# A change to a kernel

A Trainium2 kernel in raw Bass for eight cores. Each change is traced through the code before it is run; then its result is given, and at the end why.

## The inputs

From the reference program:

~~~python
kernel_name = 'mk_adaln_d1_jaxref_1024_45a2c3'
~~~

The reference program's inputs, by name, type and shape, before any split over the cores:

~~~text
L0_attn_X: float32 [8, 2048, 1024]
L0_attn_Wq: float32 [1024, 1024]
L0_attn_Wk: float32 [1024, 1024]
L0_attn_Wv: float32 [1024, 1024]
L0_attn_W_G: float32 [1024, 1024]
L0_attn_W_O: float32 [1024, 1024]
L0_ffn_W1: float32 [1024, 4096]
L0_ffn_b1: float32 [4096]
L0_ffn_quantum_phases: float32 [4096]
L0_ffn_quantum_weights_real: float32 [4096]
L0_ffn_quantum_weights_imag: float32 [4096]
L0_ffn_W2: float32 [4096, 1024]
L0_ffn_b2: float32 [1024]
L0_c: float32 [8, 1024]
L0_wmod: float32 [1024, 6144]
~~~

## The kernel

This version passes the check below. Parts that the changes do not touch are left out, as marked.

~~~python
import numpy as np
import ml_dtypes
from contextlib import ExitStack
import concourse.bass as bass
import concourse.mybir as mybir
from concourse.bass_utils import run_bass_kernel_spmd
F32 = mybir.dt.float32
BF16 = mybir.dt.bfloat16
AF = mybir.ActivationFunctionType
ALU = mybir.AluOpType
AX = mybir.AxisListType
S, D, H, DH = 2048, 1024, 8, 128
DFF = 4096
NT = 4
NHEAD = NT * H
MAGIC = 12582912.0
PI_HI = float(np.float32(3.140625))
PI_LO = float(np.float32(np.pi - 3.140625))
GAMMAS = 1.0 - np.exp2(-5.0 - np.arange(8, dtype=np.float64))
GAMMA_C = [float(g ** 128) for g in GAMMAS]
def host_constants():
    cst = {}
    cst["id_bf"] = np.eye(128, dtype=np.float32).astype(ml_dtypes.bfloat16)
    n = np.arange(128, dtype=np.float64)
    keep = (n[None, :] >= n[:, None])
    cst["keep"] = keep.astype(np.float32)
    cst["cols"] = np.concatenate(
        [np.stack([GAMMAS[h] ** (-n) for h in range(8)], axis=1),
         np.full((128, 1), 1e-5),
         np.stack([1e-6 * 128.0 * GAMMAS[h] ** (-2.0 * n) for h in range(8)], axis=1)],
        axis=1).astype(np.float32)
    return cst
STREAM = [("ca", dk) for dk in range(8)] + [("sa", dk) for dk in range(8)]
N_EARLY = len(STREAM)
STREAM += [("x", 4 + i) for i in range(12)]
N_X = len(STREAM)
STREAM += [("x2", i) for i in range(16)]
ITEM = {key: i for i, key in enumerate(STREAM)}
MODSEG = {"sa": 0, "ca": 1, "ga": 2, "sb": 3, "cb": 4, "gb": 5}
COLUMN = {key: i for i, key in enumerate([(nm, k) for nm in ("ga", "sb", "cb", "gb") for k in range(8)])}
def stream_table():
    slot, nth, behind = [], [], {}
    count, last = [0] * 8, [None] * 8
    for i in range(len(STREAM)):
        s = i % 8 if i < N_EARLY else (i - N_EARLY) % 4 if i < N_X + 8 else (i - N_X) % 2
        slot.append(s)
        nth.append(count[s])
        if last[s] is not None:
            behind[i] = last[s]
        count[s] += 1
        last[s] = i
    return slot, nth, behind
def row_slot_table():
    place = {}
    for k in range(8):
        place[("ga", k)] = k
        place[("wo", k)] = k if k < 4 else k + 4
    for nm in ("sb", "cb"):
        for k in range(8):
            place[(nm, k)] = (0, 1, 8, 9)[k % 4]
    for k in range(8):
        place[("gb", k)] = (2, 3, 0, 1)[k % 4]
    table, count = {}, [0] * 12
    for key, slot in place.items():
        table[key] = (slot, count[slot])
        count[slot] += 1
    return table
WO_ORDER = (4, 5, 0, 1, 2, 3, 6, 7)
def vg_kind(t, j):
    first, second = ("g", "v") if t == 0 else ("v", "g")
    return (first if j < 8 else second), (j % 8) // 4, j % 4
HT_STEP = [[], [], [], [], [], [], [0, 1, 2], [3, 4, 5, 6, 7]]
MOD_STEP = [[], [], [0], [1], [2, 3], [4], [5, 6], [7]]
def bank_table():
    order = [("hT", 0, dk) for dk in range(8)] + [("vg", 0, j) for j in range(16)]
    first = len(order)
    for t in range(NT):
        for j in range(16 if t > 0 else 0):
            order.append(("vg", t, j))
        for s in range(8):
            n = 8 * t + s
            order.append(("q", n))
            order.append(("k", n))
            if t > 0:
                order.append(("wo", t - 1, s))
            if t == 0:
                order += [("hT", 1, dk) for dk in HT_STEP[s]]
    for fk in range(32):
        order.append(("w1", 0, fk))
        if 10 <= fk < 18:
            order.append(("wo", 3, fk - 10))
    wide = order.index(("wo", 3, 7)) + 1
    for t in range(NT):
        if t > 0:
            order += [("w1", t, fk) for fk in range(32)]
        if t == 0:
            order += [("w2", 0, m) for m in range(8)]
        else:
            for m in range(8):
                order.append(("w2", t, m))
    table, count = {}, [0] * 8
    for i, key in enumerate(order):
        b = i % 8 if i < first else (i - first) % 3 if i < wide else (i - wide + 3) % 8
        table[key] = (b, count[b])
        count[b] += 1
    return table, order
def build_program():
    nc = bass.Bass("TRN2", target_bir_lowering=False)
    X_h = nc.dram_tensor("L0_attn_X", [S, D], F32, kind="ExternalInput").ap()
    Wq_h = nc.dram_tensor("Wq_by_head", [D, D], F32, kind="ExternalInput").ap()
    Wk_h = nc.dram_tensor("Wk_by_head", [D, D], F32, kind="ExternalInput").ap()
    Wv_h = nc.dram_tensor("L0_attn_Wv", [D, D], F32, kind="ExternalInput").ap()
    Wg_h = nc.dram_tensor("L0_attn_W_G", [D, D], F32, kind="ExternalInput").ap()
    Wo_h = nc.dram_tensor("L0_attn_W_O", [D, D], F32, kind="ExternalInput").ap()
    W1_h = nc.dram_tensor("L0_ffn_W1", [D, DFF], F32, kind="ExternalInput").ap()
    W2_h = nc.dram_tensor("L0_ffn_W2", [DFF, D], F32, kind="ExternalInput").ap()
    vec_h = nc.dram_tensor("vecs", [128, 128], F32, kind="ExternalInput").ap()
    b2_h = nc.dram_tensor("L0_ffn_b2", [1, D], F32, kind="ExternalInput").ap()
    c_h = nc.dram_tensor("c_row", [1, D], F32, kind="ExternalInput").ap()
    wmT_h = nc.dram_tensor("wmod_T", [6 * D, D], F32, kind="ExternalInput").ap()
    cst_h = {}
    for name, arr in host_constants().items():
        dt = BF16 if arr.dtype == ml_dtypes.bfloat16 else F32
        cst_h[name] = nc.dram_tensor(name, list(arr.shape), dt, kind="ExternalInput").ap()
    x2_h = nc.dram_tensor("x2_scratch", [S, D], F32).ap()
    out_h = nc.dram_tensor("OUT", [S, D], F32, kind="ExternalOutput").ap()
    BASE = 16512
    def at(name, off, shape, dtype=F32):
        return nc.alloc_sbuf_tensor_at(name, shape, dtype, offset=BASE + off)
# ... lines 130 to 134 left out
    wo = at("wo", 65536, [128, 8, 1024], BF16)
# ... lines 136 to 143 left out
    A = 131072
# ... lines 145 to 162 left out
    slots += [at(f"slot{4 + i}", A + 8192 + 4096 * i, [128, 1024]) for i in range(4)]
    rows = [at("row0", 194560, [128, 1024]), at("row1", 202752, [128, 1024]),
            at("row2", 106496, [128, 1024]), at("row3", 110592, [128, 1024])]
    rows += [at(f"row{4 + i}", 65536 + 4096 * i, [128, 1024]) for i in range(4)]
    rows += [at(f"row{8 + i}", 172032 + 4096 * i, [128, 1024]) for i in range(2)]
    rows += [at(f"row{10 + i}", 163840 + 4096 * i, [128, 1024]) for i in range(2)]
    wvf = [at(f"wvf{k}", 65536 + 4096 * k if k < 4 else 98304 + 4096 * (k - 4), [128, 1024])
           for k in range(8)]
    diag = [at("diag0", 77824, [128, 8, 128]), at("diag1", 194560, [128, 8, 128])]
    xres = [at(f"xres{i}", 188416 + 2048 * i, [128, 512]) for i in range(3)]
    quant = at("quant", 188416, [128, 6, 96])
    gb = at("gb", 194560, [128, 1024])
    gbb2 = at("gbb2", 198656, [128, 1024])
    ga = at("ga", 198656, [128, 1024])
    u_b = [at(f"u{i}", 202752 + 1024 * i, [128, 512], BF16) for i in range(2)]
    t_b = [at(f"t{i}", 204800 + 2048 * i, [128, 512]) for i in range(2)]
    C = 208896
    id_bf = at("id_bf_sb", C, [128, 128], BF16)
    ones = at("ones_sb", C + 256, [128, 128])
# ... lines 182 to 203 left out
    gb_c = at("gb_c", C + 2496, [128, 8])
    sgn_c = at("sgn_c", C + 2528, [128, 8])
    dummy = at("dummy", C + 2560, [128, 2])
    b1_c = vecs[:, 0:32]
    hbuf = [hT0, hT1]
    def hT_of(tt):
        return hbuf[tt % 2] if tt < 4 else hT0
    slot_of, nth_of, behind = stream_table()
    row_of = row_slot_table()
    banks, order = bank_table()
    with ExitStack() as ctx:
        def sem(name):
            return ctx.enter_context(nc.semaphore(name))
        psum = [ctx.enter_context(nc.psum_tensor(f"pb{i}", [128, 512], F32)) for i in range(8)]
        s_vecs = sem("s_vecs_loaded")
        s_cols = sem("s_cols_loaded")
        s_keep = sem("s_keep_loaded")
        s_id = sem("s_identity_loaded")
        s_ones = sem("s_ones_written")
        s_b2 = sem("s_b2_loaded")
        s_crow = sem("s_c_row_loaded")
        s_crm = sem("s_c_row_spread_mm")
        s_maskg = sem("s_maskg_built")
        s_x0 = [sem(f"s_x0_{c}_loaded") for c in range(4)]
        s_x0v = sem("s_x0_var_ready")
        s_x0s = sem("s_x0_std_ready")
        s_x0n = sem("s_x0_normalised")
        s_h0 = sem("s_h0_modulated")
        s_ld = [sem(f"s_slot{i}_loaded") for i in range(8)]
        s_cons = sem("s_stream_item_used")
        s_ca1 = sem("s_first_scale_column_ready")
        s_hc = sem("s_h0_scaled")
        s_sab = sem("s_first_shift_spread")
        s_wvf = [sem(f"s_wvf{k}_loaded") for k in range(8)]
        s_vm = sem("s_wv_means_ready")
        s_wvl = sem("s_wv_left_half_centred_dve")
# ... lines 240 to 248 left out
        s_v = sem("s_dve_chain")
# ... lines 250 to 257 left out
        s_bcol = sem("s_second_mod_columns")
        s_wg = [sem(f"s_wg{k}_loaded") for k in range(8)]
        s_wqk = [sem(f"s_wqk_head{h}_loaded") for h in range(8)]
        s_w1 = [sem(f"s_w1q{q}_loaded") for q in range(4)]
        s_w2 = [sem(f"s_w2q{q}_loaded") for q in range(4)]
        s_sc = sem("s_scores_mm")
        s_ktp = sem("s_kT_mm")
        s_mask = sem("s_scores_masked")
        s_ktm = sem("s_kT_copied")
        s_kv = sem("s_kv_mm")
        s_m3 = sem("s_m123_ready")
        s_m4 = sem("s_m4_ready")
        s_mb = sem("s_mb_cast")
        s_mp = sem("s_mp_cast")
        s_av = sem("s_av_mm")
        s_gsq = sem("s_gn_squares")
        s_gstd = sem("s_gn_std")
        s_gated = sem("s_gated_ready")
        s_xl = [sem(f"s_xres{i}_loaded") for i in range(3)]
        s_st = [sem(f"s_xres{i}_stored") for i in range(3)]
        s_l2v = sem("s_ln2_var_ready")
        s_l2s = sem("s_ln2_std_ready")
        s_sin = sem("s_sin_ready")
        s_act = sem("s_act_ready")
        s_outr = sem("s_out_ready")
        s_tr = [sem(f"s_hpre{c}_transposed") for c in range(4)]
        s_gtr = [sem(f"s_gated{i}_transposed") for i in range(3)]
        s_h2 = sem("s_h_modulated_in_place")
        def wait_full(eng, key):
            b, u = banks[key]
            eng.wait_ge(s_full[b], u + 1)
        def wait_copied(eng, key):
            b, u = banks[key]
            eng.wait_ge(s_free[b], u + 1)
        def bank(key):
            return psum[banks[key][0]]
        def sem_full(key):
            return s_full[banks[key][0]]
        def sem_copied(key):
            return s_free[banks[key][0]]
        with nc.Block("blk") as blk:
            @blk.sync
            def _(sync):
                def issue(key):
                    kind, k = key
                    i = ITEM[key]
                    dst = slots[slot_of[i]]
                    if kind in MODSEG:
                        src = wmT_h[MODSEG[kind] * 1024 + k * 128:MODSEG[kind] * 1024 + (k + 1) * 128, :]
                    elif kind == "x":
                        src = X_h[k * 128:(k + 1) * 128, :]
                    else:
                        for e in (2 * k, 2 * k + 1):
                            sync.wait_ge(s_st[e % 3], 16 * (e // 3 + 1))
                        src = x2_h[k * 128:(k + 1) * 128, :]
                    if i in behind:
                        sync.wait_ge(s_cons, behind[i] + 1)
                    sync.dma_start(dst[:, :], src).then_inc(s_ld[slot_of[i]], 16)
                def res_load(n):
                    e = n % 32
                    rows, cs = slice((e // 2) * 128, (e // 2 + 1) * 128), slice((e % 2) * 512, (e % 2 + 1) * 512)
                    if n >= 32:
                        sync.wait_ge(s_st[e % 3], 16 * (e // 3 + 1))
                        src = x2_h[rows, cs]
                    else:
                        src = X_h[rows, cs]
                    sync.dma_start(xres[n % 3][:, :], src).then_inc(s_xl[n % 3], 16)
                def res_store(n):
                    e = n % 32
                    rows, cs = slice((e // 2) * 128, (e // 2 + 1) * 128), slice((e % 2) * 512, (e % 2 + 1) * 512)
                    if n < 32:
                        wait_copied(sync, ("wo", e // 8, e % 8))
                        dst = x2_h[rows, cs]
                    else:
                        sync.wait_ge(s_outr, e + 1)
                        dst = out_h[rows, cs]
                    sync.dma_start(dst, xres[n % 3][:, :]).then_inc(s_st[n % 3], 16)
                    if 3 <= n + 2 < 64:
                        sync.wait_ge(s_st[(n - 1) % 3], 16 * ((n - 1) // 3 + 1))
                        res_load(n + 2)
                def transposed(tt):
                    for c in range(4):
                        last = ("x", 4 * tt + c) if tt < 4 else ("x2", 4 * (tt - 4) + c)
                        sync.wait_ge(s_cons, ITEM[last] + 1)
                        sync.dma_start_transpose(hT_of(tt)[:, :, c * 128:(c + 1) * 128], hpre[:, c, :]
                                                 ).then_inc(s_tr[c], 16)
                def gated_transposed(n):
                    sync.wait_ge(s_gated, n + 1)
                    if n % 8 == 0 and n >= 16:
                        wait_full(sync, ("wo", n // 8 - 2, 7))
                    sync.dma_start_transpose(
                        gT[(n // 8) % 2][:, n % 8, :].rearrange("p (c d) -> p c d", c=4),
                        gated[n % 3][:, :, :].rearrange("p c d -> p (c d)")).then_inc(s_gtr[n % 3], 16)
                def first_x(c):
                    sync.dma_start(x0[c][:, :], X_h[c * 128:(c + 1) * 128, :]).then_inc(s_x0[c], 16)
                for c in range(4):
                    first_x(c)
                for dk in range(8):
                    issue(("ca", dk))
                for dk in range(8):
                    if dk < 4:
                        sync.wait_ge(s_wg[4 + dk], 16)
                    issue(("sa", dk))
                for k in range(8):
                    if k == 4:
                        sync.wait_ge(s_x0n, 4)
                    sync.dma_start(wvf[k][:, :], Wv_h[k * 128:(k + 1) * 128, :]).then_inc(s_wvf[k], 16)
                for c in range(4):
                    sync.wait_ge(s_wqk[c], 32)
                    issue(("x", 4 + c))
                sync.wait_ge(s_qdone, 1)
                for n in range(3):
                    res_load(n)
                for n in range(2):
                    gated_transposed(n)
                for c in range(4):
                    issue(("x", 8 + c))
                for n in range(2, 8):
                    gated_transposed(n)
                wait_full(sync, ("k", 7))
                sync.wait_ge(s_wod, 8)
                transposed(2)
                for g in range(8):
                    if g >= 2:
                        gated_transposed(6 + g)
                    res_store(g)
                    if g % 2 == 0:
                        issue(("x", 12 + g // 2))
                for n in (14, 15):
                    gated_transposed(n)
                wait_full(sync, ("k", 15))
                transposed(3)
                for g in range(8):
# ... lines 391 to 395 left out
                for n in (22, 23):
                    gated_transposed(n)
                wait_full(sync, ("k", 23))
                transposed(4)
                for g in range(8):
# ... lines 401 to 409 left out
                for t in range(NT):
                    if 1 <= t < 3:
                        for c in range(4):
                            issue(("x2", 4 * t + 4 + c))
                    for m in range(8):
                        if t < 3 and m == 0:
                            wait_full(sync, ("w1", t, 31))
                            transposed(5 + t)
                        res_store(32 + 8 * t + m)
                for i in range(3):
                    sync.wait_ge(s_st[i], 16 * len(range(i, 64, 3)))
            @blk.gpsimd
            def _(gpsimd):
                def head_weights(h):
                    for dst, src in ((wq, Wq_h), (wk, Wk_h)):
                        gpsimd.dma_start(dst[:, h, :, :], src[h * 128:(h + 1) * 128, :]
                                         ).then_inc(s_wqk[h], 16)
                def centre_right(k):
                    gpsimd.wait_ge(s_vm, k + 1)
                    gpsimd.tensor_tensor(wv[:, k, 512:1024].rearrange("p (h d) -> p h d", h=4),
                                         wvf[k][:, 512:1024].rearrange("p (h d) -> p h d", h=4),
                                         vmean[:, k, 4:8].unsqueeze(2).to_broadcast([128, 4, 128]),
                                         ALU.add).then_inc(s_wvp, 1)
                def row_load(nm, k):
                    slot, _ = row_of[(nm, k)]
                    if nm in MODSEG:
                        src = wmT_h[MODSEG[nm] * 1024 + k * 128:MODSEG[nm] * 1024 + (k + 1) * 128, :]
                    else:
                        src = Wo_h[k * 128:(k + 1) * 128, :]
                    gpsimd.dma_start(rows[slot][:, :], src).then_inc(s_lr[slot], 16)
                def summed(nm, k):
                    gpsimd.wait_ge(s_col, COLUMN[(nm, k)] + 1)
                def w1_block(q, dk):
                    gpsimd.dma_start(w1[q][:, dk, :],
                                     W1_h[dk * 128:(dk + 1) * 128, q * 1024:(q + 1) * 1024]
                                     ).then_inc(s_w1[q], 16)
                def w2_block(q, f):
                    fk = 8 * q + f
                    gpsimd.dma_start(w2[q][:, f, :], W2_h[fk * 128:(fk + 1) * 128, :]).then_inc(s_w2[q], 16)
# ... lines 449 to 480 left out
                def hpre_free(tt):
                    for c in range(4):
                        gpsimd.wait_ge(s_tr[c], 16 * (tt - 1))
# ... lines 484 to 489 left out
                for k in range(8):
# ... lines 491 to 493 left out
                    row_load("cb", k)
                wait_full(gpsimd, ("wo", 1, 7))
                for k in range(2):
                    row_load("gb", k)
                for k in range(2, 4):
                    summed("cb", k + 2)
                    row_load("gb", k)
                for k in range(4, 8):
                    summed("gb", k - 4)
                    row_load("gb", k)
                for dk in range(8):
                    wait_full(gpsimd, ("vg", 3, 7 + dk))
                    w1_block(0, dk)
                gpsimd.dma_start(gbb2[:, :], b2_h.to_broadcast([128, D])).then_inc(s_b2, 16)
                for h in range(8):
                    wait_full(gpsimd, ("q", 24 + h))
                    w1_block(1, h)
                    w1_block(2, h)
                for h in range(8):
                    wait_full(gpsimd, ("w1", 0, h) if h > 0 else ("k", 31))
                    w1_block(3, h)
                gpsimd.wait_ge(s_gated, 32)
                for f in range(8):
                    wait_full(gpsimd, ("w1", 0, f + 8))
                    w2_block(0, f)
                gpsimd.wait_ge(s_cons, ITEM[("x2", 7)] + 1)
                for f in range(8):
                    wait_full(gpsimd, ("w1", 0, f + 16))
                    w2_block(1, f)
                wait_full(gpsimd, ("wo", 3, 7))
                for f in range(8):
                    wait_full(gpsimd, ("w1", 0, f + 24))
                    w2_block(2, f)
                for f in range(8):
                    w2_block(3, f)
            @blk.tensor
            def _(tensor):
                pos = [0]
                def take(key):
                    assert order[pos[0]] == key, (order[pos[0]], key)
                    pos[0] += 1
                    b, u = banks[key]
                    if u > 0:
                        tensor.wait_ge(s_free[b], u)
                    return psum[b]
                def transposes_h(tt, dk):
                    p = take(("hT", tt, dk))
                    if dk == 0:
                        tensor.wait_ge(s_cons, ITEM[("x", 4 * tt + 3)] + 1)
                    for c in range(4):
                        mm = tensor.matmul(p[:, c * 128:(c + 1) * 128], hpre[:, c, dk * 128:(dk + 1) * 128],
                                           id_bf[:, :], start=True, stop=True)
                    mm.then_inc(sem_full(("hT", tt, dk)), 1)
                def first_transposes():
                    p = [take(("hT", 0, dk)) for dk in range(8)]
                    for c in range(4):
                        tensor.wait_ge(s_x0n, c + 1)
                        for dk in range(8):
                            mm = tensor.matmul(p[dk][:, c * 128:(c + 1) * 128],
                                               hpre[:, c, dk * 128:(dk + 1) * 128],
                                               id_bf[:, :], start=True, stop=True)
                            if c == 3:
                                mm.then_inc(sem_full(("hT", 0, dk)), 1)
# ... lines 557 to 596 left out
                def gate_rows(i):
                    t = 1 if i == 0 else 4
                    tensor.wait_ge(s_diag, i + 1)
                    tensor.wait_ge(s_mask, 8 * t)
                    tensor.wait_ge(s_ktm, 8 * t)
                    for half in range(2):
                        tensor.matmul(psum[3 + half][:, :], ones[:, :], diag[i][:, 4 * half:4 * half + 4, :],
                                      start=True, stop=True).then_inc(s_rowf, 1)
# ... lines 605 to 618 left out
                def proj(name, wt, n):
                    t, h = n // 8, n % 8
                    p = take((name, n))
                    if t == 0:
                        tensor.wait_ge(s_wqk[h], 32)
                    for dk in range(8):
                        mm = tensor.matmul(p[:, :], wt[:, h, dk, :], hT_of(t)[:, dk, :],
                                           start=(dk == 0), stop=(dk == 7))
                    mm.then_inc(sem_full((name, n)), 1)
# ... lines 628 to 681 left out
                def out_proj(t, g):
                    c, half = g // 2, g % 2
                    p = take(("wo", t, g))
                    if g == 0:
                        for i in range(3):
                            tensor.wait_ge(s_gtr[i], 16 * len(range(i, 8 * t + 8, 3)))
                        if t == 0:
                            tensor.wait_ge(s_wod, 8)
                    for h in range(8):
                        mm = tensor.matmul(p[:, :], gT[t % 2][:, h, c * 128:(c + 1) * 128],
                                           wo[:, h, half * 512:(half + 1) * 512],
                                           start=(h == 0), stop=(h == 7))
                    mm.then_inc(sem_full(("wo", t, g)), 1)
                def tail(t, j):
                    n0 = 8 * t
                    if j == 0:
                        skt(n0 + 7)
                    elif j == 1:
                        av(n0 + 6)
                        kv(n0 + 7)
                    elif j == 3:
                        av(n0 + 7)
                def w2_part(p, m, fks, first, last):
                    c, half = m // 2, m % 2
                    for fk in fks:
                        mm = tensor.matmul(p[:, :], act[:, fk, c * 128:(c + 1) * 128],
                                           w2[fk // 8][:, fk % 8, half * 512:(half + 1) * 512],
                                           start=(first and fk == fks[0]), stop=(last and fk == fks[-1]))
                    return mm
# ... lines 711 to 792 left out
            def _(scalar):
                def hT_copy(tt, dk):
                    key = ("hT", tt, dk)
                    wait_full(scalar, key)
                    scalar.activation(hT_of(tt)[:, dk, :], bank(key)[:, :], AF.Identity,
                                      bias=sa_c[:, dk:dk + 1], scale=ca_c[:, dk:dk + 1]
                                      ).then_inc(sem_copied(key), 1)
                def modulate(tt, dk):
                    sc, bi = (ca_c, sa_c) if tt < 4 else (cb_c, sb_c)
                    if dk == 0:
                        for c in range(4):
                            scalar.wait_ge(s_tr[c], 16 * (tt - 1))
                        if tt == 4:
                            scalar.wait_ge(s_bcol, 1)
                    scalar.activation(hT_of(tt)[:, dk, :], hT_of(tt)[:, dk, :], AF.Identity,
                                      bias=bi[:, dk:dk + 1], scale=sc[:, dk:dk + 1]).then_inc(s_h2, 1)
                def first_scale(dk):
                    scalar.wait_ge(s_ca1, dk + 1)
                    wait_copied(scalar, ("hT", 0, dk))
                    scalar.activation(hT1[:, dk, :], hT0[:, dk, :], AF.Copy, scale=ca_c[:, dk:dk + 1]
                                      ).then_inc(s_hc, 1)
                def first_modulate(dk):
                    scalar.wait_ge(s_cons, ITEM[("sa", dk)] + 1)
                    scalar.wait_ge(s_hc, dk + 1)
                    scalar.activation(hT0[:, dk, :], hT0[:, dk, :], AF.Identity,
                                      bias=sa_c[:, dk:dk + 1], scale=ca_c[:, dk:dk + 1]).then_inc(s_h0, 1)
                def centre_left(k):
                    scalar.wait_ge(s_vm, k + 1)
                    for h in range(4):
                        op = scalar.activation(wv[:, k, h * 128:(h + 1) * 128], wvf[k][:, h * 128:(h + 1) * 128],
                                               AF.Identity, bias=vmean[:, k, h:h + 1])
                    op.then_inc(s_wva, 1)
                def gate_copy(i, dst):
                    for half in range(2):
                        scalar.wait_ge(s_rowf, 2 * i + half + 1)
                        scalar.activation(dst[:, half * 512:(half + 1) * 512], psum[3 + half][:, :], AF.Copy
                                          ).then_inc(s_rowc, 1)
                def vg_copy(t, j):
                    w, half, c = vg_kind(t, j)
                    key = ("vg", t, j)
                    if t > 0 and j == 8:
                        scalar.wait_ge(s_gated, 8 * t)
                    wait_full(scalar, key)
                    dst = v_sb if w == "v" else g_sb
                    scalar.activation(dst[:, c, half * 512:(half + 1) * 512], bank(key)[:, :],
                                      AF.Copy if w == "v" else AF.Silu).then_inc(sem_copied(key), 1)
                def k_copy(n):
                    key = ("k", n)
                    wait_full(scalar, key)
                    scalar.activation(kring[n % 2][:, :, :], bank(key)[:, :], AF.Copy
                                      ).then_inc(sem_copied(key), 1)
                def ktm_copy(n):
                    scalar.wait_ge(s_ktp, n + 1)
                    scalar.activation(ktm[n % 2][:, :, :], psum[4][:, :], AF.Copy,
                                      scale=cols[:, n % 8:n % 8 + 1]).then_inc(s_ktm, 1)
                def squares(n):
                    p = psum[6 + n % 2]
                    scalar.wait_ge(s_av, n + 1)
                    for c in range(4):
                        op = scalar.activation(junk[:, c, :], p[:, c * 128:(c + 1) * 128], AF.Square,
                                               accum_out=ss[:, n % 2, c:c + 1])
                    op.then_inc(s_gsq, 1)
                    scalar.wait_ge(s_gsq, n + 1)
                    scalar.activation(gstd[:, n % 2, :], ss[:, n % 2, :], AF.Sqrt,
                                      bias=cols[:, 9 + n % 8:10 + n % 8], scale=1.0 / 128.0
                                      ).then_inc(s_gstd, 1)
                def m4_cast(n):
                    h = n % 8
                    scalar.wait_ge(s_m4, n + 1)
                    scalar.activation(mp[:, h, :], mst[:, h, :], AF.Copy, scale=GAMMA_C[h]
                                      ).then_inc(s_mp, 1)
                def m_cast(n):
                    scalar.wait_ge(s_m3, n + 1)
                    scalar.activation(mb[:, :, :], chain[n % 2][:, :, :], AF.Copy,
                                      scale=GAMMA_C[n % 8]).then_inc(s_mb, 1)
                def ln_std(b):
                    scalar.wait_ge(s_lnv, b)
                    scalar.activation(stdA[:, :], mvA[:, :, 1], AF.Sqrt, bias=cols[:, 8:9]
                                      ).then_inc(s_lns, 1)
                def ln2_std(t):
                    scalar.wait_ge(s_l2v, 4 * (t + 1))
                    scalar.activation(std2[:, 4 * t:4 * t + 4], mv2[:, 4 * t:4 * t + 4, 1], AF.Sqrt,
                                      bias=cols[:, 8:9]).then_inc(s_l2s, 1)
# ... lines 876 to 889 left out
                def tail_behind(t, j):
                    if j == 1:
                        m_cast(8 * t + 7)
# ... lines 893 to 978 left out
            def _(vector):
                chained = [0]
                def after(inst):
                    chained[0] += 1
                    inst.then_inc(s_v, 1)
                    vector.wait_ge(s_v, chained[0])
                def loaded(key):
                    i = ITEM[key]
                    vector.wait_ge(s_ld[slot_of[i]], 16 * (nth_of[i] + 1))
                    return slots[slot_of[i]]
                def quantum_args():
                    x, k, r = [quant[:, i, :] for i in (0, 1, 2)]
                    th, b1 = vecs[:, 32:64], vecs[:, 0:32]
                    vector.tensor_copy(x[:, 0:32], th)
                    vector.tensor_scalar(x[:, 32:64], th, float(np.pi / 2), None, ALU.add)
                    after(vector.scalar_tensor_tensor(x[:, 64:96], b1, 0.1, th, ALU.mult, ALU.add))
                    after(vector.tensor_scalar(k, x, float(1.0 / np.pi), MAGIC, ALU.mult, ALU.add))
                    after(vector.tensor_scalar(k, k, MAGIC, None, ALU.subtract))
                    after(vector.scalar_tensor_tensor(r, k, -PI_HI, x, ALU.mult, ALU.add))
                    after(vector.scalar_tensor_tensor(r, k, -PI_LO, r, ALU.mult, ALU.add))
                    vector.sem_inc(s_qarg, 1)
                def quantum_signs():
                    k, r, p, sg = [quant[:, i, :] for i in (1, 2, 3, 5)]
                    after(vector.tensor_scalar(p, k, 0.5, MAGIC, ALU.mult, ALU.add))
                    after(vector.tensor_scalar(p, p, MAGIC, None, ALU.subtract))
                    after(vector.scalar_tensor_tensor(p, p, -2.0, k, ALU.mult, ALU.add))
                    after(vector.scalar_tensor_tensor(p, p, -2.0, p, ALU.mult, ALU.mult))
                    after(vector.tensor_scalar(sg, p, 1.0, None, ALU.add))
                    vector.tensor_copy(be_c[:, :], r[:, 64:96])
                def quantum_amplitude():
                    sc, sg = quant[:, 4, :], quant[:, 5, :]
                    wr, wi = vecs[:, 64:96], vecs[:, 96:128]
                    vector.wait_ge(s_qsin, 1)
                    after(vector.tensor_mul(sc[:, 0:64], sc[:, 0:64], sg[:, 0:64]))
                    vector.tensor_mul(sc[:, 0:32], sc[:, 0:32], wi)
                    after(vector.tensor_mul(sc[:, 32:64], sc[:, 32:64], wr))
                    after(vector.tensor_add(sc[:, 0:32], sc[:, 0:32], sc[:, 32:64]))
                    after(vector.scalar_tensor_tensor(sc[:, 0:32], sc[:, 0:32], 0.1, wi, ALU.mult, ALU.mult))
                    after(vector.tensor_mul(ap_c[:, :], sc[:, 0:32], sg[:, 64:96]))
                    vector.sem_inc(s_qdone, 1)
                def ln_stats(srcs, part=range(4)):
                    for c in part:
                        x = srcs(c)
                        vector.bn_stats(st6[:, c, 0, :], x[:, 0:512])
                        op = vector.bn_stats(st6[:, c, 1, :], x[:, 512:1024])
                    if 3 not in part:
                        return
                    after(op)
                    for c in range(4):
                        op = vector.bn_aggr(mvA[:, c, :], st6[:, c, :, :])
                    op.then_inc(s_lnv, 1)
                def ln_normalise(b, srcs, used, part=range(4)):
                    if 0 in part:
                        vector.wait_ge(s_lns, b)
                        after(vector.reciprocal(rstdA[:, :], stdA[:, :]))
                        if b <= 2:
                            wait_full(vector, ("hT", b - 1, 7))
                    for c in part:
                        if b == 3:
                            vector.wait_ge(s_tr[c], 16)
                        vector.tensor_scalar(hpre[:, c, :], srcs(c)[:, :], mvA[:, c, 0:1], rstdA[:, c:c + 1],
                                             ALU.subtract, ALU.mult).then_inc(used, 1)
                def ln2_reciprocal(t):
                    vector.wait_ge(s_l2s, t + 1)
                    after(vector.reciprocal(rstd2[:, 4 * t:4 * t + 4], std2[:, 4 * t:4 * t + 4]))
                def ln2_normalise(t, c):
                    i = 4 * t + c
                    vector.wait_ge(s_tr[c], 16 * (t + 2))
                    x = loaded(("x2", i))
                    vector.tensor_scalar(hpre[:, c, :], x[:, :], mv2[:, i, 0:1], rstd2[:, i:i + 1],
                                         ALU.subtract, ALU.mult).then_inc(s_cons, 1)
                def first_stats(c):
                    vector.wait_ge(s_x0[c], 16)
                    vector.bn_stats(st6[:, c, 0, :], x0[c][:, 0:512])
                    after(vector.bn_stats(st6[:, c, 1, :], x0[c][:, 512:1024]))
                    after(vector.bn_aggr(mvA[:, c, :], st6[:, c, :, :]))
                    vector.sem_inc(s_x0v, 1)
                def first_normalise(c):
                    vector.wait_ge(s_x0s, c + 1)
                    after(vector.reciprocal(rstdA[:, c:c + 1], stdA[:, c:c + 1]))
                    vector.tensor_scalar(hpre[:, c, :], x0[c][:, :], mvA[:, c, 0:1], rstdA[:, c:c + 1],
                                         ALU.subtract, ALU.mult).then_inc(s_x0n, 1)
                def first_column(name, dk, dst):
                    x = loaded((name, dk))
                    vector.scalar_tensor_tensor(x[:, :], x[:, :], 1.0, silu_r[:, :], ALU.mult, ALU.mult,
                                                accum_out=dst[:, dk:dk + 1]).then_inc(s_cons, 1)
                    vector.wait_ge(s_cons, ITEM[(name, dk)] + 1)
                def scale_column(dk):
                    first_column("ca", dk, ca_c)
                    vector.tensor_scalar(ca_c[:, dk:dk + 1], ca_c[:, dk:dk + 1], 1.0, None, ALU.add
                                         ).then_inc(s_ca1, 1)
                def shift_column(dk):
                    first_column("sa", dk, sa_c)
                    vector.tensor_copy(sa_b[:, dk, :], sa_c[:, dk:dk + 1].to_broadcast([128, 128])
                                       ).then_inc(s_sab, 1)
                def row_loaded(nm, k):
                    slot, nth = row_of[(nm, k)]
                    vector.wait_ge(s_lr[slot], 16 * (nth + 1))
                    return rows[slot]
                def mod_column(nm, k, dst):
                    x = row_loaded(nm, k)
                    vector.scalar_tensor_tensor(x[:, :], x[:, :], 1.0, silu_r[:, :], ALU.mult, ALU.mult,
                                                accum_out=dst[:, k:k + 1]).then_inc(s_col, 1)
                def clamp_column(nm, col, dg):
                    vector.wait_ge(s_col, COLUMN[(nm, 7)] + 1)
                    after(vector.tensor_scalar(sgn_c[:, :], col[:, :], 0.0, 0.5, ALU.is_ge, ALU.subtract))
                    after(vector.scalar_tensor_tensor(col[:, :], col[:, :], 2.0, sgn_c[:, :], ALU.mult, ALU.mult))
                    after(vector.tensor_scalar(col[:, :], col[:, :], 0.25, 2.0, ALU.max, ALU.mult))
                    after(vector.tensor_mul(col[:, :], sgn_c[:, :], col[:, :]))
                    vector.tensor_mul(dg[:, :, :], id_bf[:, :].unsqueeze(1).to_broadcast([128, 8, 128]),
                                      col[:, :].unsqueeze(2).to_broadcast([128, 8, 128])).then_inc(s_diag, 1)
                def wo_scale(k):
                    x = row_loaded("wo", k)
                    vector.tensor_mul(wo[:, k, :], x[:, :], ga[:, :]).then_inc(s_wod, 1)
                def wv_means(k):
                    mean = vmean[:, k, :]
                    vector.wait_ge(s_wvf[k], 16)
                    after(vector.tensor_reduce(mean, wvf[k][:, :].rearrange("p (h d) -> p h d", h=8),
                                               AX.X, ALU.add))
                    vector.tensor_scalar(mean, mean, -1.0 / 128.0, None, ALU.mult).then_inc(s_vm, 1)
                def centre_left(k):
                    vector.wait_ge(s_vm, k + 1)
                    vector.tensor_add(wv[:, k, 0:512].rearrange("p (h d) -> p h d", h=4),
                                      wvf[k][:, 0:512].rearrange("p (h d) -> p h d", h=4),
                                      vmean[:, k, 0:4].unsqueeze(2).to_broadcast([128, 4, 128])
                                      ).then_inc(s_wvl, 1)
                def first_v_copy(j):
                    key = ("vg", 0, j)
                    _, half, c = vg_kind(0, j)
                    wait_full(vector, key)
                    vector.tensor_copy(v_sb[:, c, half * 512:(half + 1) * 512], bank(key)[:, :]
                                       ).then_inc(sem_copied(key), 1)
                def second_modulate(dk):
                    key = ("hT", 1, dk)
                    wait_full(vector, key)
                    vector.tensor_scalar(hT1[:, dk, :], bank(key)[:, :], ca_c[:, dk:dk + 1], sa_c[:, dk:dk + 1],
                                         ALU.mult, ALU.add).then_inc(sem_copied(key), 1)
                def q_copy(n):
                    key = ("q", n)
                    wait_full(vector, key)
                    vector.tensor_copy(qring[n % 3][:, :, :],
                                       bank(key)[:, :].rearrange("p (c d) -> p c d", c=4)
                                       ).then_inc(sem_copied(key), 1)
                def mask(n):
                    h = n % 8
                    vector.wait_ge(s_sc, n + 1)
                    vector.tensor_mul(abuf[n % 2][:, :, :],
                                      psum[3][:, :].rearrange("p (c d) -> p c d", c=4),
                                      maskg[:, h, :].unsqueeze(1).to_broadcast([128, 4, 128])
                                      ).then_inc(s_mask, 1)
                def states(n):
# ... lines 1130 to 1136 left out
                    for c in range(4 if t < 3 else 3):
                        dst = ch[:, c, :] if c < 3 else mst[:, h, :]
                        kv = psum[5][:, c * 128:(c + 1) * 128]
                        if t == 0 and c == 0:
                            op = vector.tensor_copy(dst, kv)
                        else:
                            src = mst[:, h, :] if c == 0 else ch[:, c - 1, :]
                            op = vector.scalar_tensor_tensor(dst, src, GAMMA_C[h], kv, ALU.mult, ALU.add)
                        if c < 2:
                            after(op)
                        elif c == 2:
                            op.then_inc(s_m3, 1)
                            if t < 3:
# ... lines 1150 to 1158 left out
                    for c in range(4):
                        op = vector.scalar_tensor_tensor(gated[n % 3][:, c, :],
                                                         psum[6 + n % 2][:, c * 128:(c + 1) * 128],
                                                         grs[:, n % 2, c:c + 1],
                                                         g_sb[:, c, h * 128:(h + 1) * 128],
                                                         ALU.mult, ALU.mult)
                    op.then_inc(s_gated, 1)
                def residual(t, g):
                    key, n = ("wo", t, g), 8 * t + g
                    xr = xres[n % 3]
                    wait_full(vector, key)
                    vector.wait_ge(s_xl[n % 3], 16 * (n // 3 + 1))
                    vector.tensor_add(xr[:, :], bank(key)[:, :], xr[:, :]).then_inc(sem_copied(key), 1)
                    wait_copied(vector, key)
                    op = vector.bn_stats(st6w[:, g % 2, :], xr[:, :])
                    if g % 2 == 1:
                        after(op)
                        vector.bn_aggr(mv2[:, 4 * t + g // 2, :], st6w[:, :, :]).then_inc(s_l2v, 1)
                def tail(t, j):
                    n0 = 8 * t
                    if j == 0:
                        mask(n0 + 7)
                        if t >= 1:
                            ln2_reciprocal(t - 1)
                    elif j == 1:
                        states(n0 + 7)
                        gate(n0 + 6)
                    elif j == 3:
                        gate(n0 + 7)
                def from_stream(t):
                    return lambda c: loaded(("x", 4 * t + c))
                def in_slots(t):
                    return lambda c: slots[slot_of[ITEM[("x", 4 * t + c)]]]
                first_stats(0)
                for c in range(1, 4):
# ... lines 1194 to 1215 left out
                for t in range(NT):
# ... lines 1217 to 1248 left out
                    for s in range(8):
# ... lines 1250 to 1268 left out
                        if t == 2 and s % 2 == 1:
                            mod_column("cb", s // 2, cb_c)
                        if t == 3 and s in (1, 3):
                            mod_column("gb", 6 + s // 2, gb_c)
                for t in range(NT):
                    if t == 2:
                        ln2_reciprocal(3)
                    for fk in range(32):
                        key, n = ("w1", t, fk), 32 * t + fk
                        if t == 0:
                            tail(3, fk)
                        tb = t_b[n % 2]
                        if n >= 2:
                            vector.wait_ge(s_act, n - 1)
                        vector.wait_ge(s_sin, n + 1)
                        vector.scalar_tensor_tensor(tb[:, :], u_b[n % 2][:, :], ap_c[:, fk:fk + 1],
                                                    bank(key)[:, :], ALU.mult, ALU.add
                                                    ).then_inc(sem_copied(key), 1)
                        wait_copied(vector, key)
                        vector.tensor_scalar(act[:, fk, :], tb[:, :], b1_c[:, fk:fk + 1], 0.0,
                                             ALU.add, ALU.max).then_inc(s_act, 1)
                        if t == 0 and 10 <= fk < 18:
                            residual(3, fk - 10)
                        if t == 0 and fk == 4:
                            clamp_column("gb", gb_c, diag[1])
                        if t == 0 and 5 <= fk < 9:
                            ln2_normalise(1, fk - 5)
                        if t == 0 and fk == 20:
                            vector.wait_ge(s_b2, 16)
                            vector.wait_ge(s_rowc, 4)
                            vector.tensor_mul(gbb2[:, :], gbb2[:, :], gb[:, :]).then_inc(s_gbb2, 1)
                        if 1 <= t < 3 and fk in (20, 22, 24, 26):
                            ln2_normalise(t + 1, (fk - 20) // 2)
                    for m in range(8):
                        key, e = ("w2", t, m), 8 * t + m
                        n, cs = 32 + e, slice((m % 2) * 512, (m % 2 + 1) * 512)
                        tb, xr = t_b[m % 2], xres[n % 3]
                        if e == 0:
                            vector.wait_ge(s_gbb2, 1)
                        vector.wait_ge(s_xl[n % 3], 16 * (n // 3 + 1))
                        after(vector.tensor_add(xr[:, :], xr[:, :], gbb2[:, cs]))
                        wait_full(vector, key)
                        vector.tensor_mul(tb[:, :], bank(key)[:, :], gb[:, cs]).then_inc(sem_copied(key), 1)
                        wait_copied(vector, key)
                        vector.tensor_add(xr[:, :], xr[:, :], tb[:, :]).then_inc(s_outr, 1)
    return nc
_CACHED = {}
def kernel(**inputs):
    nc = _CACHED.get("nc")
# ... lines 1318 to 1321 left out
    def f32(k):
        return np.ascontiguousarray(np.asarray(inputs[k]))
    def columns(a, n):
        return np.asarray(a).reshape(n, 128).T
    X, Cc = f32("L0_attn_X"), f32("L0_c")
    base = {}
# ... lines 1328 to 1349 left out
~~~

## The check

Each version is built for the chip and then run in the instruction-level simulator with its race detector on. The run must end, and the outputs must be finite and agree with the reference within bounds. A version can fail by a data race, a semaphore race, a deadlock, NaN or inf, wrong values, a read of memory that it has not written, or a refusal by the build. The simulator fills memory that was never written with NaN and refuses most reads of bytes that still belong to an earlier tile.

## Change 1, to the kernel above

~~~diff
--- before.py
+++ after.py
@@ -65,6 +65,9 @@
         table[key] = (slot, count[slot])
         count[slot] += 1
     return table
+def xres_table():
+    place = [n % 5 if n < 32 else (n - 32) % 3 for n in range(64)]
+    return place, [place[:n].count(place[n]) for n in range(64)]
 WO_ORDER = (4, 5, 0, 1, 2, 3, 6, 7)
 def vg_kind(t, j):
     first, second = ("g", "v") if t == 0 else ("v", "g")
@@ -169,7 +172,7 @@
     wvf = [at(f"wvf{k}", 65536 + 4096 * k if k < 4 else 98304 + 4096 * (k - 4), [128, 1024])
            for k in range(8)]
     diag = [at("diag0", 77824, [128, 8, 128]), at("diag1", 194560, [128, 8, 128])]
-    xres = [at(f"xres{i}", 188416 + 2048 * i, [128, 512]) for i in range(3)]
+    xres = [at(f"xres{i}", 188416 + 2048 * i if i < 3 else 192512 + 2048 * i, [128, 512]) for i in range(5)]
     quant = at("quant", 188416, [128, 6, 96])
     gb = at("gb", 194560, [128, 1024])
     gbb2 = at("gbb2", 198656, [128, 1024])
@@ -210,6 +213,7 @@
         return hbuf[tt % 2] if tt < 4 else hT0
     slot_of, nth_of, behind = stream_table()
     row_of = row_slot_table()
+    xr_of, xr_nth = xres_table()
     banks, order = bank_table()
     with ExitStack() as ctx:
         def sem(name):
@@ -273,8 +277,8 @@
         s_gsq = sem("s_gn_squares")
         s_gstd = sem("s_gn_std")
         s_gated = sem("s_gated_ready")
-        s_xl = [sem(f"s_xres{i}_loaded") for i in range(3)]
-        s_st = [sem(f"s_xres{i}_stored") for i in range(3)]
+        s_xl = [sem(f"s_xres{i}_loaded") for i in range(5)]
+        s_st = [sem(f"s_xres{i}_stored") for i in range(5)]
         s_l2v = sem("s_ln2_var_ready")
         s_l2s = sem("s_ln2_std_ready")
         s_sin = sem("s_sin_ready")
@@ -298,6 +302,8 @@
         with nc.Block("blk") as blk:
             @blk.sync
             def _(sync):
+                def stored(n):
+                    sync.wait_ge(s_st[xr_of[n]], 16 * (xr_nth[n] + 1))
                 def issue(key):
                     kind, k = key
                     i = ITEM[key]
@@ -308,7 +314,7 @@
                         src = X_h[k * 128:(k + 1) * 128, :]
                     else:
                         for e in (2 * k, 2 * k + 1):
-                            sync.wait_ge(s_st[e % 3], 16 * (e // 3 + 1))
+                            stored(e)
                         src = x2_h[k * 128:(k + 1) * 128, :]
                     if i in behind:
                         sync.wait_ge(s_cons, behind[i] + 1)
@@ -317,11 +323,11 @@
                     e = n % 32
                     rows, cs = slice((e // 2) * 128, (e // 2 + 1) * 128), slice((e % 2) * 512, (e % 2 + 1) * 512)
                     if n >= 32:
-                        sync.wait_ge(s_st[e % 3], 16 * (e // 3 + 1))
+                        stored(e)
                         src = x2_h[rows, cs]
                     else:
                         src = X_h[rows, cs]
-                    sync.dma_start(xres[n % 3][:, :], src).then_inc(s_xl[n % 3], 16)
+                    sync.dma_start(xres[xr_of[n]][:, :], src).then_inc(s_xl[xr_of[n]], 16)
                 def res_store(n):
                     e = n % 32
                     rows, cs = slice((e // 2) * 128, (e // 2 + 1) * 128), slice((e % 2) * 512, (e % 2 + 1) * 512)
@@ -331,9 +337,17 @@
                     else:
                         sync.wait_ge(s_outr, e + 1)
                         dst = out_h[rows, cs]
-                    sync.dma_start(dst, xres[n % 3][:, :]).then_inc(s_st[n % 3], 16)
-                    if 3 <= n + 2 < 64:
-                        sync.wait_ge(s_st[(n - 1) % 3], 16 * ((n - 1) // 3 + 1))
+                    sync.dma_start(dst, xres[xr_of[n]][:, :]).then_inc(s_st[xr_of[n]], 16)
+                    if 5 <= n + 3 < 32:
+                        stored(n - 2)
+                        res_load(n + 3)
+                    elif n == 31:
+                        for m in (30, 31, 27):
+                            stored(m)
+                        for m in range(32, 35):
+                            res_load(m)
+                    elif 35 <= n + 2 < 64:
+                        stored(n - 1)
                         res_load(n + 2)
                 def transposed(tt):
                     for c in range(4):
@@ -376,6 +390,8 @@
                     gated_transposed(n)
                 wait_full(sync, ("k", 7))
                 sync.wait_ge(s_wod, 8)
+                for n in (3, 4):
+                    res_load(n)
                 transposed(2)
                 for g in range(8):
                     if g >= 2:
@@ -416,8 +432,8 @@
                             wait_full(sync, ("w1", t, 31))
                             transposed(5 + t)
                         res_store(32 + 8 * t + m)
-                for i in range(3):
-                    sync.wait_ge(s_st[i], 16 * len(range(i, 64, 3)))
+                for n in range(61, 64):
+                    stored(n)
             @blk.gpsimd
             def _(gpsimd):
                 def head_weights(h):
@@ -504,7 +520,6 @@
                 for dk in range(8):
                     wait_full(gpsimd, ("vg", 3, 7 + dk))
                     w1_block(0, dk)
-                gpsimd.dma_start(gbb2[:, :], b2_h.to_broadcast([128, D])).then_inc(s_b2, 16)
                 for h in range(8):
                     wait_full(gpsimd, ("q", 24 + h))
                     w1_block(1, h)
@@ -516,6 +531,10 @@
                 for f in range(8):
                     wait_full(gpsimd, ("w1", 0, f + 8))
                     w2_block(0, f)
+                for n in (28, 29):
+                    gpsimd.wait_ge(s_st[xr_of[n]], 16 * (xr_nth[n] + 1))
+                wait_copied(gpsimd, ("wo", 3, 6))
+                gpsimd.dma_start(gbb2[:, :], b2_h.to_broadcast([128, D])).then_inc(s_b2, 16)
                 gpsimd.wait_ge(s_cons, ITEM[("x2", 7)] + 1)
                 for f in range(8):
                     wait_full(gpsimd, ("w1", 0, f + 16))
@@ -1165,9 +1184,9 @@
                     op.then_inc(s_gated, 1)
                 def residual(t, g):
                     key, n = ("wo", t, g), 8 * t + g
-                    xr = xres[n % 3]
+                    xr = xres[xr_of[n]]
                     wait_full(vector, key)
-                    vector.wait_ge(s_xl[n % 3], 16 * (n // 3 + 1))
+                    vector.wait_ge(s_xl[xr_of[n]], 16 * (xr_nth[n] + 1))
                     vector.tensor_add(xr[:, :], bank(key)[:, :], xr[:, :]).then_inc(sem_copied(key), 1)
                     wait_copied(vector, key)
                     op = vector.bn_stats(st6w[:, g % 2, :], xr[:, :])
@@ -1293,7 +1312,7 @@
                             clamp_column("gb", gb_c, diag[1])
                         if t == 0 and 5 <= fk < 9:
                             ln2_normalise(1, fk - 5)
-                        if t == 0 and fk == 20:
+                        if t == 0 and fk == 27:
                             vector.wait_ge(s_b2, 16)
                             vector.wait_ge(s_rowc, 4)
                             vector.tensor_mul(gbb2[:, :], gbb2[:, :], gb[:, :]).then_inc(s_gbb2, 1)
@@ -1302,10 +1321,10 @@
                     for m in range(8):
                         key, e = ("w2", t, m), 8 * t + m
                         n, cs = 32 + e, slice((m % 2) * 512, (m % 2 + 1) * 512)
-                        tb, xr = t_b[m % 2], xres[n % 3]
+                        tb, xr = t_b[m % 2], xres[xr_of[n]]
                         if e == 0:
                             vector.wait_ge(s_gbb2, 1)
-                        vector.wait_ge(s_xl[n % 3], 16 * (n // 3 + 1))
+                        vector.wait_ge(s_xl[xr_of[n]], 16 * (xr_nth[n] + 1))
                         after(vector.tensor_add(xr[:, :], xr[:, :], gbb2[:, cs]))
                         wait_full(vector, key)
                         vector.tensor_mul(tb[:, :], bank(key)[:, :], gb[:, cs]).then_inc(sem_copied(key), 1)
~~~

### Trace

1. Hunks in order.
 - `xres_table` gives each n a buffer (n % 5 for n < 32, then (n-32) % 3) and a use index.
 - `xres` grows to five tiles of 2048 bytes.
 - `xr_of, xr_nth` are bound.
 - `s_xl` and `s_st` become five each.
 - `stored(n)` is added on sync; `issue`, `res_load` and `res_store` use it.
 - `res_store` gets three branches: load n+3, a special case at n == 31, and load n+2.
 - Sync adds `res_load` of 3 and 4 after `sync.wait_ge(s_wod, 8)`.
 - The final waits become `stored` of 61, 62 and 63.
 - The gpsimd load of `gbb2` moves to after `w2_block(0, f)`, behind three waits.
 - `residual` and the w2 loop index by the table.
 - The `gbb2` multiply moves from fk 20 to fk 27.

2. Addresses. xres0..2 stay at 188416, 190464 and 192512, ending at 194560. xres3 is 192512+6144 = 198656 and xres4 is 200704, ending at 202752. That is exactly the span of `ga` and `gbb2` (198656, 4096 bytes). `gb` and `diag1` end at 198656, and `row1` and `u_b` begin at 202752, so the printed neighbours are clear. The allocations in lines 130 to 134 and 145 to 162 are left out.

3. Does the first load of xres3/4 hit `ga` while it is still read? `wo_scale` reads `ga` with `.then_inc(s_wod, 1)` for eight k. Sync passes `sync.wait_ge(s_wod, 8)` before `res_load(3)` and `res_load(4)`. The count of 8 covers all eight reads, and each of those follows the write of `ga` that it consumes.

4. Which loads run for n < 32? Loads 0, 1, 2 come early, then 3, 4. At `res_store(0)` and `res_store(1)`, n+3 is 3 and 4, so `5 <= n + 3` fails. At n = 2, `stored(0)` is taken and load 5 goes to slot 0. At n = 15, `stored(13)` precedes load 18, slot 3, last used by 13. At n = 28, `stored(26)` precedes load 31, slot 1. For n = 29 and 30 no branch fires, since n+2 is 31 and 32. Every n up to 31 is loaded once, and each reused slot's store has ended.

5. Semaphore values. Slot 0 serves 0, 5, ..., 30, so `stored(30)` waits for 112. Slot 1 serves 1, ..., 31, also 112. Slot 2 ends at 27, value 96. A later store on the same semaphore needs its own load, which follows `stored` of the preceding user, so increments of two stores never mix. The same chain separates loads on `s_xl`: `residual` waits for its load before the store can start. No ambiguous wait results.

6. The store is not the only reader of an xres buffer. `residual` runs `vector.tensor_add(...).then_inc(sem_copied(key), 1)`, then `wait_copied(vector, key)`, then `op = vector.bn_stats(st6w[:, g % 2, :], xr[:, :])`. `res_store` waits only on `wait_copied(sync, ("wo", e // 8, e % 8))`, the add. Is every `bn_stats` finished before its buffer is overwritten? For the ordinary branch, load n+3 overwrites the buffer of n-2 after sync has seen the add of n. `bn_stats(n-2)` sits ahead of that add in the vector queue. The Trainium skill's PSUM page calls the VectorE queue strict FIFO. An `after(op)` on an odd-g statistics instruction also stands between them. For n = 15: `bn_stats` of 13 is odd, and `after(op)` waits for it before residuals 14 and 15. This branch is ordered.

7. The n == 31 branch, with the same question. After the store of 31, sync runs `for m in (30, 31, 27): stored(m)` and then `res_load` of 32, 33, 34.
 - Load 32 goes to slot 0, last user 30. `bn_stats(30)` comes before the add of 31 on vector, and sync waited for that add.
 - Load 34 goes to slot 2, last user 27, long past.
 - Load 33 goes to slot 1, last user 31. `bn_stats(31)` reads `xres[1]` after the add of 31. Sync knows that the add ended and that the store DMA ended; neither follows `bn_stats(31)`. The store starts from the same `sem_copied` increment that releases `bn_stats`, so the two run side by side.

8. Does another wait close it? Inside `res_load(33)` the only wait is `stored(e)` with e = 1, value 16 on `s_st[1]`, already met. `res_load(32)` takes `stored(0)`. All of this lies in one function, so the left-out sync lines 401 to 409 cannot stand between the store of 31 and load 33. The increment issued past `bn_stats(31)` is `s_l2v` on `bn_aggr`, preceded by `s_v` through `after(op)`. None of the waits listed is on `s_l2v` or `s_v`. The DMA page says a full completion count proves that DMA's data landed; it says nothing of a vector read of the same source.

9. Did the earlier form have this gap? There `res_store(31)` loaded 33 into slot 0, last used by 30. Slot 1, used by 31, was refilled by load 34 only after `sync.wait_ge(s_outr, 1)`, which vector raises after `bn_stats(31)`. The new table restarts at n = 32, so 33 now lands on 31's buffer one step earlier. The unordered pair is new: `bn_stats` reading 190464..192512 against a DMA write of the same bytes.

10. The phase from n = 32 on. `res_store(33)` takes `stored(32)` and loads 35 into slot 0, and so on to n = 61 loading 63. The readers there are vector adds that finish before `s_outr`, which the store waits for. Final waits 61, 62 and 63 cover slots 2, 0 and 1; the last users of slots 3 and 4, 28 and 29, are waited for by gpsimd.

11. The `gbb2` load. Gpsimd waits for `s_st[3]` and `s_st[4]` at 96, the sixth and last use of each. Then `wait_copied(gpsimd, ("wo", 3, 6))` means the add of 30 is done, and `bn_stats(29)` with its `after` precedes that add, as does `bn_stats(28)`. These overwrites are ordered.

12. Could the moved load deadlock? Residual 30 runs at fk 16, needing w1 chunks issued earlier on gpsimd. Vector waits on `s_b2` at fk 27, after residuals 28 to 30. Only `w2_block(1, f)` and later are queued behind, and these are not needed by w1. The multiply precedes `s_gbb2`, used at e == 0. No cycle appears in the printed lines.

13. Weighing. One fault stands: load 33 into `xres[1]` has no ordering after `bn_stats(31)`. In time the store probably outlasts the statistics, so values would likely survive, but the missing order holds on every schedule and the race detector is on. The forecast is a data race on that buffer.

Verdict before the run: it fails with a data race (chance of passing: 10 in 100).

### Result

The version failed with a data race.

~~~text
RaceCondition: Single-core race (core 0)
WRITE(xres1_121) without proper synchronization with prior op READ(xres1_121) which is DVE instruction #670, but this WRITE is only synchronized with DVE instructions through #669. The current op is SDMA packets on HWDGE queue of SP (qSPDynamicHW) engines 0,1,2,3,4,5,6,7,8,9,10,11,12,13,14,15 (#157 on engine 0).
Prior Instruction I-8418 : DVE BNStats out=[dt.float32@st6w_149_set+6:[[12, 128], [1, 6]]] in=[dt.float32@xres1_121_set:[[512, 128], [1, 512]]]  update:S[s_dve_chain]++1
Current Instruction I-487 :  SP DMACopy out=[dt.float32@xres1_121_set:[[512, 128], [1, 512]]] in=[dt.float32@x2_scratch_set+512:[[1024, 128], [1, 512]]] queue=qSPDynamicHW mode=Copy oob_is_err=True cce_op=AluOpType.bypass single_packet=False ant_dge_precooked=True  update:S[s_xres1_loaded]+=16
~~~

## Trying a fix

Step 7 found this. READ #670, I-8418, writing `st6w_149_set+6`, is `bn_stats(31)`; #669 is the awaited add. WRITE I-487, from `x2_scratch_set+512`, is load 33. Sync must wait for vector work beyond those statistics: the sixteenth `s_l2v`, raised after their `s_v` wait.

~~~diff
--- before.py
+++ after.py
@@ -345,4 +345,5 @@
                         for m in (30, 31, 27):
                             stored(m)
+                        sync.wait_ge(s_l2v, 16)
                         for m in range(32, 35):
                             res_load(m)
~~~

Each of the four t values raises `s_l2v` four times, so 16 is its final total and no later increment can blur the wait. The last `bn_aggr` follows `bn_stats(31)` and its `s_v` wait, which orders load 33. Residual 31 needs none of loads 32 to 34, so the wait should not deadlock. A second fault in the moved `gbb2` load or in an overlap with left-out tiles could still show, but the printed orders hold. Chance of passing: 90 in 100.

The patched version passed the check.

The run confirms that the added wait ends the reported race and that no other fault shows in the simulator; the patched version was not run on a chip. It cures the fault and keeps the whole change. Load 32, whose buffer's statistics were already ordered, now also waits for the last `bn_aggr`, and a wait placed after load 32 would do.

## Why change 1 failed

The deciding rule comes from the code and the message: a finished store of a buffer does not order its other reader, even when one increment released both. Before the change the same lines were safe because the buffer of 31 was refilled by load 34, behind the first `s_outr` increment, which vector raises past that read.

On a chip nothing orders the pair either. The Trainium skill's DMA page puts about 2 µs of fixed cost on each DMA, so the store probably outlasts the statistics; corruption is possible but not shown (not run).

The trace in hindsight. The forecast was right, and by the real cause. Steps 7 and 8 decided it, and both hold. Recounted: slot 1 serves 1, 6, ..., 31, seven uses, 112; slots 3 and 4 have six each, 96; 33 % 3 = 0, so the earlier form did send load 33 away from the buffer of 31. Step 3's claim that each `wo_scale` follows the write of `ga` and step 2's clear neighbours rest partly on left-out lines; the pass of the patched version supports both in the simulator, along with the moved `gbb2` load and step 12's absence of deadlock.

To carry over. When a change renumbers a buffer rotation, list every reader of each buffer at the point where the old and new numbering meet, and check that the refill waits for the readers as well as for the store; here the last tile's statistics read was covered by no wait.
